# A change to a kernel

A Trainium2 kernel in raw Bass. Each change is traced through the code before it is run; then its result is given, and at the end why.

## The inputs

The reference program's inputs, by name, type and shape:

~~~text
L0_attn_a_x: float32 [1, 2048, 128]
L0_attn_a_Wq: float32 [128, 128]
L0_attn_a_Wk: float32 [128, 128]
L0_attn_a_Wv: float32 [128, 128]
L0_attn_b_Wq: float32 [128, 128]
L0_attn_b_bq: float32 [128]
L0_attn_b_Wk: float32 [128, 128]
L0_attn_b_bk: float32 [128]
L0_attn_b_Wv: float32 [128, 128]
L0_attn_b_bv: float32 [128]
L0_attn_b_Wp: float32 [128, 128]
L0_attn_b_bp: float32 [128]
L0_ffn_Wr: float32 [128, 8]
L0_ffn_br: float32 [8]
L0_ffn_W1: float32 [8, 128, 512]
L0_ffn_b1: float32 [8, 512]
L0_ffn_W2: float32 [8, 512, 128]
L0_ffn_b2: float32 [8, 128]
L1_attn_a_in_proj_w: float32 [512, 128]
L1_attn_a_conv_w: float32 [256, 1, 4]
L1_attn_a_conv_b: float32 [256]
L1_attn_a_x_proj_w: float32 [64, 256]
L1_attn_a_dt_proj_w: float32 [256, 64]
L1_attn_a_dt_proj_b: float32 [256]
L1_attn_a_A_log: float32 [256]
L1_attn_a_D: float32 [256]
L1_attn_a_out_proj_w: float32 [128, 256]
L1_attn_b_W_DQ: float32 [128, 32]
L1_attn_b_b_DQ: float32 [32]
L1_attn_b_W_UQ: float32 [32, 1024]
L1_attn_b_b_UQ: float32 [1024]
L1_attn_b_W_DKV: float32 [128, 32]
L1_attn_b_b_DKV: float32 [32]
L1_attn_b_W_UK: float32 [32, 1024]
L1_attn_b_b_UK: float32 [1024]
L1_attn_b_W_UV: float32 [32, 1024]
L1_attn_b_b_UV: float32 [1024]
L1_attn_b_W_QR: float32 [32, 256]
L1_attn_b_b_QR: float32 [256]
L1_attn_b_W_KR: float32 [128, 32]
L1_attn_b_b_KR: float32 [32]
L1_attn_b_W_O: float32 [1024, 128]
L1_attn_b_b_O: float32 [128]
L1_ffn_kernel: float32 [128, 128]
L1_ffn_bias: float32 [128]
L1_ffn_a: float32 [128, 16]
L1_ffn_b: float32 [16, 128]
L2_attn_a_W_in: float32 [128, 512]
L2_attn_a_conv_w: float32 [256, 1, 3]
L2_attn_a_conv_b: float32 [256]
L2_attn_a_W_B: float32 [256, 16]
L2_attn_a_W_C: float32 [256, 16]
L2_attn_a_A: float32 [16]
L2_attn_a_D: float32 [256]
L2_attn_a_W_out: float32 [256, 128]
L2_attn_b_wq: float32 [16, 128, 8]
L2_attn_b_bq: float32 [16, 1, 8]
L2_attn_b_wk: float32 [16, 128, 8]
L2_attn_b_bk: float32 [16, 1, 8]
L2_attn_b_wv: float32 [16, 128, 8]
L2_attn_b_bv: float32 [16, 1, 8]
L2_attn_b_wo: float32 [128, 128]
L2_attn_b_bo: float32 [128]
L2_ffn_wi: float32 [512, 128]
L2_ffn_bi: float32 [512]
L2_ffn_wo: float32 [128, 512]
L2_ffn_bo: float32 [128]
L2_ffn_lora_A: float32 [8, 16, 128]
L2_ffn_lora_B: float32 [8, 512, 16]
L2_ffn_gate_w: float32 [8, 128]
L2_ffn_gate_b: float32 [8]
L3_attn_a_Wq: float32 [128, 128]
L3_attn_a_Wk: float32 [128, 128]
L3_attn_a_Wv: float32 [128, 128]
L3_attn_a_Wkl: float32 [128, 128]
L3_attn_a_Wvl: float32 [128, 128]
L3_attn_a_haar_Wk: float32 [4, 8, 8]
L3_attn_a_haar_Wv: float32 [4, 8, 8]
L3_attn_a_haar_scale: float32 [4]
L3_attn_a_Wg: float32 [128, 256]
L3_attn_a_bg: float32 [128]
L3_attn_a_Wgo: float32 [1, 128]
L3_attn_a_bgo: float32 [1]
L3_attn_a_Wo: float32 [128, 128]
L3_attn_a_bo: float32 [128]
L3_attn_b_w_qkv: float32 [128, 384]
L3_attn_b_w_out: float32 [128, 128]
L3_attn_b_b_out: float32 [128]
L3_attn_b_mask_logits: float32 [5]
L3_ffn_gate_w: float32 [128, 8]
L3_ffn_gate_b: float32 [8]
L3_ffn_w1: float32 [8, 128, 512]
L3_ffn_b1: float32 [8, 512]
L3_ffn_w2: float32 [8, 512, 128]
L3_ffn_b2: float32 [8, 128]
~~~

## The kernel

This version passes the check below. Parts that the changes do not touch are left out, as marked.

~~~python
from contextlib import ExitStack
import numpy as np
import concourse.bass as bass
from concourse import mybir
F32 = mybir.dt.float32
BF16 = mybir.dt.bfloat16
ACT = mybir.ActivationFunctionType
ALU = mybir.AluOpType
AX = mybir.AxisListType
P = 128
T = 2048
D = 128
NT = T // P
CW = 512
NC = T // CW
# ... lines 16 to 18 left out
def chunk(c):
    return slice(c * CW, (c + 1) * CW)
def tile(i):
    return slice(i * P, (i + 1) * P)
class Chain:
    def __init__(self, eng, sem, base=0, at=0):
        self.eng, self.sem, self.base, self.n = eng, sem, base, at
    def link(self, ins):
        ins.then_inc(self.sem, 1)
        self.n += 1
        self.eng.wait_ge(self.sem, self.n + self.base)
class Stage:
    def __init__(self, g, name):
        self.nc, self.name, self.stack = g.nc, f"{g.stage_count}_{name}", ExitStack()
        g.stage_count += 1
    def __enter__(self):
        return self
    def __exit__(self, *e):
        return self.stack.__exit__(*e)
    def sem(self, name):
        return self.nc.alloc_semaphore(f"{self.name}_{name}")
    def sb(self, name, shape, dt=F32):
        return self.stack.enter_context(self.nc.sbuf_tensor(f"{self.name}_{name}", shape, dt))
    def ps(self, name, shape, dt=F32):
        return self.stack.enter_context(self.nc.psum_tensor(f"{self.name}_{name}", shape, dt))
class Job:
    def __init__(self, out, pairs, bias=None, func=None, table=None):
        self.out, self.pairs, self.bias, self.func, self.table = out, pairs, bias, func, table
# ... lines 47 to 53 stand in the diff
    with Stage(g, "norm") as st:
        back = [st.ps(f"back{i}", [P, CW]) for i in range(2)]
        head = [st.ps(f"head{i}", [P, CW]) for i in range(2)]
        fwd = [st.ps(f"fwd{i}", [P, CW]) for i in range(2)]
# ... lines 58 to 70 left out
        if heads is not None:
            jobs = heads.jobs
# ... lines 73 to 85 left out
        def evict_on_act(act, n):
            c, job, _who, _k = steps[n]
            act.wait_ge(summed, n + 1)
            act.activation(job.out[:, chunk(c)], ring[n % 4][0:job.out.shape[0], :], job.func or ACT.Identity,
                           bias=0.0 if job.bias is None else job.bias).then_inc(on_act, 1)
# ... lines 91 to 105 left out
        def first_part(act, n):
            if heads.turned is not None:
                act.wait_ge(turned, n + 1)
                act.activation(part(0, n), of(heads.rest, n), ACT.Identity).then_inc(first_done, 1)
            else:
                act.wait_ge(summed, n + 1)
                b = steps[n][1].bias
                act.activation(part(0, n), ring[n % 4][:], ACT.Identity, bias=0.0 if b is None else b).then_inc(first_done, 1)
# ... lines 114 to 125 left out
        def second_part(act, n):
            act.wait_ge(on_dve if heads.turned is None else first_less, n + 1)
            act.activation(part(1, n), of(heads.rest, n), ACT.Identity).then_inc(second_done, 1)
# ... lines 129 to 136 left out
        with nc.Block() as block:
            @block.tensor
            def _(pe):
# ... lines 140 to 145 left out
                def score_chunk(c):
                    wait_for_chunk(c)
                    if c == 0:
                        pe.wait_ge(router[2], 16)
# ... lines 150 to 207 left out
            def _(dve):
# ... lines 209 to 249 left out
                if not last:
# ... lines 251 to 288 left out
                    if router is not None:
                        dve.wait_ge(router[2], 16)
                        dve.wait_ge(logits_ready, NC)
                        dve.tensor_tensor(g.yT[:, 0:NT * E_N], head[0][:, 0:NT * E_N], router[1], ALU.add).then_inc(logits_done, 1)
            @block.gpsimd
            def _(pool):
                for c in range(NC if bias is not None else 0):
                    x = X[:, chunk(c)].rearrange("p (t d) -> p t d", d=D)
                    pool.tensor_tensor(x, x, bias.unsqueeze(1).to_broadcast([P, TPC, D]), ALU.add).then_inc(biased, 1)
# ... lines 298 to 324 left out
            def _(act):
# ... lines 326 to 329 left out
                def normalize(c):
# ... lines 331 to 333 left out
                    for k, i in enumerate(others(c)):
                        act.activation(centred[:, c % 2, tile(k)], X[:, tile(i)], ACT.Identity, bias=minus_mean[:, i:i + 1]).then_inc(centred_ready, 1)
# ... lines 336 to 338 left out
                    for k, i in enumerate(others(c)):
                        act.wait_ge(centred_ready, len(others(0)) * c + k + 1)
                        act.activation(xn[:, c % 2, tile(i % TPC)], centred[:, c % 2, tile(k)], ACT.Identity, scale=rstd[:, i:i + 1]).then_inc(act_xn_ready, 1)
                def turn_out(c):
                    act.wait_ge(fwd_ready, c + 1)
                    act.activation(nT[:, chunk(c)], fwd[c % 2][:], ACT.Identity).then_inc(nT_ready, 1)
                if not last:
# ... lines 346 to 354 left out
                    if jobs:
                        act.wait_ge(jobs_ready, 16)
# ... lines 357 to 363 left out
                    act.activation(nT[:, T - CW:T - HALF], tail[0][:, 0:HALF], ACT.Identity).then_inc(nT_ready, 1)
# ... lines 365 to 367 left out
                    if heads is not None and heads.turned is not None:
                        first_part(act, 0)
                        first_part(act, 1)
                    if heads is not None:
# ... lines 372 to 379 left out
                    for c in range(NC if heads is not None and heads.bv is None else 0):
                        act.wait_ge(v_ready, c + 1)
                        act.activation(heads.Vt[:, c * TPC:(c + 1) * TPC, :, 0:DH],
# ... lines 383 to 388 stand in the diff
                        sp.wait_ge(done, ITEMS - 1)
                        heads.rows.copy_queries(sp, a)
                        sp.wait_ge(done, ITEMS)
# ... lines 392 to 397 left out
def project(g, name, jobs, weights):
    nc = g.nc
    NB = 8
    with Stage(g, name) as st:
# ... lines 402 to 404 left out
        for c in range(NC):
            for job in jobs:
                who = "act" if job.func is not None or (len(steps) % 2 == 0) else "dve"
                count[who] += 1
                steps.append((c, job, who, count[who]))
        with nc.Block() as block:
            @block.tensor
            def _(pe):
                pe.wait_ge(weights, 16)
                for n, (c, job, _w, _k) in enumerate(steps):
# ... lines 415 to 417 left out
                    M = job.out.shape[0]
# ... lines 419 to 423 left out
            def _(act):
                act.wait_ge(weights, 16)
                for n, (c, job, who, _k) in enumerate(steps):
                    if who == "act":
                        act.wait_ge(summed, n + 1)
                        M = job.out.shape[0]
                        act.activation(job.out[:, chunk(c)], banks[n % NB][0:M, :], job.func or ACT.Identity,
                                       bias=0.0 if job.bias is None else job.bias).then_inc(on_act, 1)
            @block.vector
            def _(dve):
                dve.wait_ge(weights, 16)
                for n, (c, job, who, _k) in enumerate(steps):
                    if who == "dve":
                        dve.wait_ge(summed, n + 1)
                        M = job.out.shape[0]
# ... lines 439 to 443 left out
def first_attention(g):
    nc, nT, yT, W = g.nc, g.nT, g.yT, g.W
    with Stage(g, "running_sum") as st:
# ... lines 447 to 450 left out
        with nc.Block() as block:
            @block.tensor
            def _(pe):
                pe.wait_ge(g.loaded["L0a"], 16)
                for c in range(NC):
                    pe.matmul(banks[c][:], W["L0a_Wv"], nT[:, chunk(c)], start=True, stop=True).then_inc(v_ready, 1)
            @block.vector
            def _(dve):
                ch = Chain(dve, dve_done)
                ch.link(dve.memset(ones[:], 1.0))
                for c in range(NC):
                    dve.wait_ge(v_ready, c + 1)
                    ch.link(dve.tensor_tensor_scan(prefix[:, chunk(c)], ones[:], banks[c][:],
# ... lines 464 to 470 stand in the diff
NF = FFN // P
def split3(ch, dve, parts, value, rest):
    ch.link(dve.tensor_copy(parts[0], value))
    ch.link(dve.tensor_tensor(rest, value, parts[0], ALU.subtract))
# ... lines 475 to 520 stand in the diff
                def pick(sel, m):
                    ch.link(dve.tensor_reduce(m[:], v[:], AX.X, ALU.max))
                    ch.link(dve.tensor_tensor(eq[:], v[:], wide(m), ALU.is_equal))
                    ch.link(dve.tensor_tensor(eq[:], eq[:], order, ALU.mult))
                    ch.link(dve.tensor_reduce(cm[:], eq[:], AX.X, ALU.max))
                    ch.link(dve.tensor_tensor(sel[:], eq[:], wide(cm), ALU.is_equal))
# ... lines 527 to 540 stand in the diff
                    dve.wait_ge(act_out, 1)
                    ch.link(dve.tensor_scalar(tot[:], e2[:], 1.0, None, ALU.add))
                    ch.link(dve.reciprocal(tot[:], tot[:]))
# ... lines 544 to 555 stand in the diff
                    ch.link(dve.tensor_tensor(m1[:], m1[:], m2[:], ALU.add))
                    split3(ch, dve, [packed[:, :, 16 + k] for k in range(3)], m1[:], m2[:])
                dve.nop().then_inc(picks_ready, 1)
# ... lines 559 to 586 stand in the diff
                        sp.dma_start(wbuf[p][:], dram[bass.ds(k * (2 * P) + p * P, P), :]).then_inc(w_in[p], 16)
            @block.tensor
            def _(pe):
# ... lines 590 to 655 stand in the diff
HEADS, DH = 16, 8
PAIRS = 9
QK = PAIRS * DH
# ... lines 659 to 682 left out
def max_units(causal):
# ... lines 684 to 687 left out
    pairs = [(whole[4 + n], diagonal[(0, 8, 1, 9)[n]]) for n in range(4)]
    pairs += [(diagonal[low + at], diagonal[9 - low + at]) for low in (2, 3, 4) for at in (0, 8)]
    units = []
    while len(units) < 24:
        if len(units) in SINGLES:
# ... lines 693 to 740 left out
    rows = slice(h * DH, (h + 1) * DH)
# ... lines 742 to 748 left out
def head_loop(g, Vt, attnT, rows, causal):
# ... lines 750 to 754 left out
    units = max_units(causal)
    U = len(units)
    SB, PS = 3, 12
    AHEAD = 7 if causal else 8
    FIRST, WAIT = (0, 8) if causal else (AHEAD, 0)
    TURN = S - 7
# ... lines 761 to 764 left out
    N = HEADS * S
# ... lines 766 to 770 left out
    with Stage(g, "heads") as st:
# ... lines 772 to 807 left out
        with nc.Block() as block:
# ... lines 809 to 960 left out
            def _(act):
                def copy_max(h):
# ... lines 963 to 966 left out
                    act.activation(mT[h % 2][:], sps[e % SB][:, 0:P // 2].bitcast(BF16)[0:3 * NT, :], ACT.Identity).then_inc(ex_done, 1)
                def copy_out(h):
# ... lines 969 to 971 left out
                    act.activation(osb[h % 2][:], ops[:], ACT.Identity).then_inc(o_copied, 1)
                for n, t in enumerate(rows.twice):
                    act.activation(t[:], rows.q[n + 1][:], ACT.Identity, scale=2.0).then_inc(doubled, 1)
# ... lines 975 to 996 left out
            def _(dve):
# ... lines 998 to 1003 left out
                for i in range(2):
                    dve.memset(mx[i][:], -3e38).then_inc(dve_cleared, 1)
# ... lines 1006 to 1026 left out
                if causal:
                    dve.tensor_tensor(attnT[:, T // 2:], attnT[:, T // 2:], more, ALU.add).then_inc(z_joined, 1)
# ... lines 1029 to 1033 left out
def plain_attention(g):
    W, ready = g.W, g.loaded["L2b"]
    with ExitStack() as mem:
        Vt = mem.enter_context(g.nc.sbuf_tensor("L2b_v", [P, NT, HEADS, ROW], F32))
        rows = HeadRows(mem.enter_context(Stage(g, "head_rows")), SETS, TWICE, g.minus[0:3, :], True)
# ... lines 1039 to 1043 left out
        attnT = mem.enter_context(g.nc.sbuf_tensor("L2b_attnT", [P, T], F32))
        head_loop(g, Vt, attnT, rows, causal=False)
        residual_and_norm(g, [(attnT, W["L2b_wo"])], W["L2b_bo"], router=(W["L2f_gw"], W["L2f_gb"], g.loaded["L2f"]))
def rotary_attention(g):
    nc, W, ready = g.nc, g.W, g.loaded["L0b"]
    with ExitStack() as mem:
        Vt = mem.enter_context(nc.sbuf_tensor("L0b_v", [P, NT, HEADS, ROW], F32))
        rows = HeadRows(mem.enter_context(Stage(g, "head_rows")), SETS, TWICE, g.minus[0:3, :], True)
        with ExitStack() as inner:
            qT = inner.enter_context(nc.sbuf_tensor("L0b_qT", [P, T], F32))
            kT = inner.enter_context(nc.sbuf_tensor("L0b_kT", [P, T], F32))
            with Stage(g, "rotary") as st:
# ... lines 1056 to 1058 left out
                with nc.Block() as block:
                    @block.sync
                    def _(sp):
                        sp.dma_start(cos[:], g.big["rope_cos"]).then_inc(table_in, 16)
                        sp.dma_start(sin[:], g.big["rope_sin"]).then_inc(table_in, 16)
                residual_and_norm(g, *g.pending, jobs_ready=ready, tables_in=(table_in, 32), heads=Heads(rows, (qT, kT), [
                    Job(qT, [(W["L0b_Wq"], g.nT)], W["L0b_bq"], table=cos),
                    Job(qsw, [(W["L0b_Wqs"], g.nT)], W["L0b_bqs"], table=sin),
                    Job(kT, [(W["L0b_Wk"], g.nT)], W["L0b_bk"], table=cos),
# ... lines 1068 to 1074 stand in the diff
    with ExitStack() as mem:
        Vt = mem.enter_context(nc.sbuf_tensor("L3b_v", [P, NT, HEADS, ROW], F32))
        rows = HeadRows(mem.enter_context(Stage(g, "head_rows")), SETS, TWICE, g.minus[0:3, :], True)
        with ExitStack() as inner:
            qT = inner.enter_context(nc.sbuf_tensor("L3b_qT", [P, T], F32))
            kT = inner.enter_context(nc.sbuf_tensor("L3b_kT", [P, T], F32))
            with Stage(g, "filter") as st:
                basis, filt, mask = st.sb("basis", [P, N_FREQ, P]), st.sb("filt", [P, P]), st.sb("mask", [P, N_FREQ])
                filtered = [st.sb(f"filtered_{n}", [P, P]) for n in "qk"]
                basis_in, mask_ready, done, multiplied, kept = (st.sem(n) for n in ("basis_in", "mask_ready", "done", "multiplied", "kept"))
                with Stage(g, "filter_product") as product:
                    ps = product.ps("ps", [P, 2, P])
                    with nc.Block() as block:
                        @block.sync
                        def _(sp):
                            sp.dma_start(basis[:], g.big["filter_basis"].rearrange("p (f q) -> p f q", q=P)).then_inc(basis_in, 16)
                        @block.scalar
                        def _(act):
                            act.wait_ge(ready, 16)
                            act.activation(mask[:], W["L3b_mask"], ACT.Sigmoid).then_inc(mask_ready, 1)
# ... lines 1095 to 1102 left out
                        def _(dve):
# ... lines 1104 to 1106 left out
                            ch.link(dve.tensor_scalar(filt[:], basis[:, 0, :], mask[:, 0:1], None, ALU.mult))
                            for f in range(1, N_FREQ):
                                ch.link(dve.scalar_tensor_tensor(filt[:], basis[:, f, :], mask[:, f:f + 1], filt[:],
                                                                 ALU.mult, ALU.add))
                            dve.wait_ge(multiplied, 1)
                            for i in range(2):
                                dve.tensor_copy(filtered[i][:], ps[:, i, :]).then_inc(kept, 1)
                residual_and_norm(g, *g.pending, jobs_ready=ready, heads=Heads(rows, (qT, kT), [
# ... lines 1115 to 1121 stand in the diff
NBLK = T // BLK
def causal_scan_layer(g):
    nc, W, ready = g.nc, g.W, g.loaded["L1a"]
    K = 4
    with Stage(g, "mamba_mem") as mem:
# ... lines 1127 to 1130 left out
        with Stage(g, "in") as inner:
            xi = [inner.sb(f"xi{i}", [P, K - 1 + T]) for i in range(2)]
            acc = [inner.sb(f"acc{i}", [P, T]) for i in range(2)]
            residual_and_norm(g, *g.pending, jobs=[Job(xi[i][:, K - 1:], [(W["L1a_in"][:, i * P:(i + 1) * P], g.nT)]) for i in range(2)]
                    + [Job(z[i], [(W["L1a_in"][:, DI + i * P:DI + (i + 1) * P], g.nT)], None, ACT.Silu) for i in range(2)], jobs_ready=ready)
            causal_inputs(g, xi, acc, u, e)
        states = [g.nT, g.yT]
        clipped_scan(g, e, u_both, states)
        with Stage(g, "gate") as st:
# ... lines 1140 to 1149 left out
def causal_inputs(g, xi, acc, u, e):
    nc, W, ready = g.nc, g.W, g.loaded["L1a"]
    K = 4
    with Stage(g, "causal_in") as st:
# ... lines 1154 to 1164 left out
        with nc.Block() as block:
# ... lines 1166 to 1185 left out
            def _(act):
# ... lines 1187 to 1190 left out
                def silu(c):
                    for i in range(2):
                        act.wait_ge(taps, 2 * (K - 1) * c + 2 * (K - 2) + i + 1)
                        act.activation(u[i][:, chunk(c)], acc[i][:, chunk(c)], ACT.Silu,
                                       bias=W["L1a_convb"][:, i:i + 1]).then_inc(silu_done, 1)
                def copy_sizes(c):
                    for i in range(2):
# ... lines 1198 to 1200 left out
                        act.activation(acc[i][:, chunk(c)], dt_ps[n % len(dt_ps)][:], ACT.Identity,
                                       bias=W["L1a_dtb"][:, i:i + 1]).then_inc(dt_copied, 1)
# ... lines 1203 to 1206 left out
                act.activation(both[:], both_ps[:], ACT.Identity).then_inc(both_copied, 1)
# ... lines 1208 to 1222 left out
                for n, (c, i) in enumerate(steps):
                    act.wait_ge(tail_exp, n + 1)
                    act.activation(xi[i][:, chunk(c)], xi[i][:, chunk(c)], ACT.Ln, bias=1.0).then_inc(tail_ln, 1)
# ... lines 1226 to 1269 left out
def clipped_scan(g, e, u_both, states):
    nc = g.nc
    with Stage(g, "clipped") as st:
# ... lines 1273 to 1275 left out
        M = 2 * NBLK
        maps, tmp = (zero[:, 3 * i * M:3 * (i + 1) * M].rearrange("p (k i b) -> p k i b", k=3, i=2) for i in range(2))
# ... lines 1278 to 1343 left out
    nc, W, ready = g.nc, g.W, g.loaded["L1f"]
# ... lines 1345 to 1377 left out
def state_layer(g):
    nc, W, ready = g.nc, g.W, g.loaded["L2a"]
    K = 3
    with Stage(g, "ssm_mem") as mem:
# ... lines 1382 to 1388 left out
        with Stage(g, "scan") as st:
# ... lines 1390 to 1393 left out
            with nc.Block() as block:
                @block.scalar
                def _(act):
# ... lines 1397 to 1403 left out
                    for c in range(NC):
                        for i in range(2):
                            act.wait_ge(taps, 2 * (K - 1) * c + 2 * (K - 2) + i + 1)
                            act.activation(xc[i][:, chunk(c)], acc[i][:, chunk(c)], ACT.Silu,
                                           bias=W["L2a_convb"][:, i:i + 1]).then_inc(silu_done, 1)
# ... lines 1409 to 1437 left out
                def _(dve):
# ... lines 1439 to 1457 left out
                    def gate(c):
# ... lines 1459 to 1478 left out
def lora_experts(g):
    nc, nT, yT, W, ready = g.nc, g.nT, g.yT, g.W, g.loaded["L2f"]
    route(g, "pair")
    BANKS, UNITS = 3, NC * NF
    with Stage(g, "lora") as st:
        aps, eps, vps = st.ps("aps", [P, CW]), st.ps("eps", [P, CW]), st.ps("vps", [P, CW])
        hps = [st.ps(f"hps{i}", [P, CW]) for i in range(BANKS)]
# ... lines 1486 to 1488 left out
        hr = [[st.sb(f"hr{s}_{i}", [P, CW]) for i in range(2)] for s in range(2)]
# ... lines 1490 to 1494 left out
        with nc.Block() as block:
            @block.tensor
            def _(pe):
# ... lines 1498 to 1510 left out
                def base(u):
# ... lines 1512 to 1515 left out
                def first(u):
# ... lines 1517 to 1603 left out
MLA_H, DC, DK = 8, 32, 128
MLA_SCALE = 1.0 / float(np.sqrt(DK + DC))
KC = 2 * DC
def latent_attention(g):
    nc, W, ready, nT = g.nc, g.W, g.loaded["L1b"], g.nT
    with Stage(g, "mla_mem") as mem:
# ... lines 1610 to 1615 left out
        with Stage(g, "mla_loop_mem") as lm:
# ... lines 1617 to 1621 left out
            with Stage(g, "mla_prep") as st:
                vps = st.ps("vps", [P, NT, DC])
                gps = st.ps("gps", [DC + 1, MLA_H, DC])
# ... lines 1625 to 1681 left out
def latent_head_loop(g, cq, keys, mrow, minus, Vt, L, pc):
    nc = g.nc
    S = NT * 2
    U = NT * 2
    RING = 3
    SLOTS = 6
    SUMS = 4
    FIRST, LAST = SUMS + 2, 24
# ... lines 1690 to 1956 left out
    rows = slice(h * DH, (h + 1) * DH)
# ... lines 1958 to 1963 left out
LOCAL_SETS = 4
# ... lines 1965 to 1967 left out
    SETS4, AHEAD, TURN, N = LOCAL_SETS, 4, 1, HEADS * NC
# ... lines 1969 to 2157 left out
    act.activation(e, x, ACT.Relu, scale=-1.0).then_inc(low_ready, 1)
# ... lines 2159 to 2166 left out
CALLS = LEVELS + 1
STEPS = CALLS * NT
# ... lines 2169 to 2171 left out
def global_inputs(g, qp, qtok, ntok, Wc, w):
    nc, nT, W = g.nc, g.nT, g.W
# ... lines 2174 to 2179 left out
        (summed, turned, low_ready, exp_ready, rounded, q_done, n_copied, made, w_copied, q_turned, qtok_copied, share, share_exp) = (
            st.sem(n) for n in ("summed", "turned", "low_ready", "exp_ready", "rounded", "q_done", "n_copied", "made", "w_copied",
                                "q_turned", "qtok_copied", "share", "share_exp"))
# ... lines 2183 to 2237 left out
def linear_levels(g, qp, qtok, ntok, Wc, tri, means, own_head, fixed_in, glob):
    nc, nT = g.nc, g.nT
# ... lines 2240 to 2480 left out
def global_channels(g, glob_tok, local, glob, diff):
    nc = g.nc
    with Stage(g, "global_out") as st:
        back = [st.ps(f"back{c}", [P, CW]) for c in range(NC)]
        turned, copied, taken = st.sem("turned"), st.sem("copied"), st.sem("taken")
        with nc.Block() as block:
# ... lines 2487 to 2493 left out
            def _(act):
                for c in range(NC):
                    act.wait_ge(turned, c + 1)
                    act.activation(glob[:, chunk(c)], back[c][:], ACT.Identity).then_inc(copied, 1)
            @block.vector
            def _(dve):
                for c in range(NC):
                    dve.wait_ge(copied, c + 1)
                    dve.tensor_tensor(diff[:, chunk(c)], local[:, chunk(c)], back[c][:], ALU.subtract).then_inc(taken, 1)
def hale_attention(g):
    nc, nT, W, ready = g.nc, g.nT, g.W, g.loaded["L3a"]
    with Stage(g, "hale_mem") as mem:
        local = mem.sb("local", [P, T])
        with Stage(g, "hale_masks") as masks:
# ... lines 2508 to 2510 left out
            with Stage(g, "hale_qk") as st:
# ... lines 2512 to 2514 left out
                with nc.Block() as block:
                    @block.sync
                    def _(sp):
                        sp.dma_start(f[:].rearrange("p n t k -> p (n t k)"), g.big["local_masks"]).then_inc(mask_in, 16)
# ... lines 2519 to 2526 left out
        with Stage(g, "hale_global") as st:
# ... lines 2528 to 2530 left out
            qp, qtok, ntok, glob_tok, kl = (st.sb(n, [P, T]) for n in ("qp", "qtok", "ntok", "glob_tok", "kl"))
# ... lines 2532 to 2534 left out
            with nc.Block() as block:
                @block.sync
                def _(sp):
                    sp.dma_start(fixed[:], g.big["hale_fixed"]).then_inc(fixed_in, 16)
            global_inputs(g, qp, qtok, ntok, Wc, w)
            linear_levels(g, qp, qtok, ntok, Wc, tri, means, own_head, fixed_in, glob_tok)
            glob, hidden, alpha = ntok, qp, qtok
            global_channels(g, glob_tok, local, glob, kl)
            project(g, "gate_hidden", [Job(hidden, [(W["L3a_Wg"][:, 0:P], nT), (W["L3a_Wg"][:, P:2 * P], kl)], W["L3a_bg"], ACT.Silu)], ready)
            project(g, "gate", [Job(alpha, [(W["L3a_Wgo"], hidden)], W["L3a_bgo"], ACT.Sigmoid)], ready)
            with Stage(g, "mix") as mx:
                done = mx.sem("done")
                with nc.Block() as block:
                    @block.vector
                    def _(dve):
# ... lines 2550 to 2556 stand in the diff
           ("z", (MLA_H, T), F32), ("zr", (MLA_H, T), F32), ("pc", (2 * P, T), F32)]
def layout(a):
    groups = {}
    def put(group, name, rows):
        rows = np.asarray(rows)
# ... lines 2562 to 2567 left out
    def per_expert_row(v):
        return np.broadcast_to(np.tile(np.asarray(v), NT), (P, NT * E_N))
    for group, src, wr, br in (("L0f", "L0_ffn", "Wr", "br"), ("L3f", "L3_ffn", "gate_w", "gate_b")):
# ... lines 2571 to 2573 left out
    for n in ("wq", "wk", "wv"):
        put("L2b", f"L2b_{n}", a[f"L2_attn_b_{n}"].transpose(1, 0, 2).reshape(D, D))
# ... lines 2576 to 2669 left out
def local_masks():
# ... lines 2671 to 2673 left out
    before = p > w + (P - WINDOW)
    q, k = np.arange(P)[:, None], np.arange(WIDE)[None, :] - WINDOW
    window = (k <= q) & (k > q - WINDOW)
    first = window & (k >= 0)
# ... lines 2678 to 2726 left out
def shape_constants():
    c = {"ident": np.eye(P)}
    c["expert_order"] = np.broadcast_to(np.tile(E_N - np.arange(E_N), NT), (P, NT * E_N))
    c["pick24"] = np.tile(np.repeat(np.eye(E_N), P, axis=1), (3, 1))
# ... lines 2731 to 2736 left out
    pair = np.zeros((3 * P, 32))
# ... lines 2738 to 2746 left out
def build(nc, x_dram, group_dram, shapes, consts_dram, const_cols, big, out_dram, scratch):
    g = Globals()
    g.nc, g.out_dram, g.big, g.scratch, g.stage_count = nc, out_dram, big, scratch, 0
    with ExitStack() as ctx:
        def sb(name, shape, dt=F32):
            return ctx.enter_context(nc.sbuf_tensor(name, shape, dt))
        g.X, g.nT, g.yT = sb("X", [P, T]), sb("nT", [P, T]), sb("yT", [P, T])
        g.W, g.loaded, tiles = {}, {}, {}
        for group, members in shapes.items():
# ... lines 2756 to 2760 left out
            g.loaded[group] = ctx.enter_context(nc.semaphore(f"loaded_{group}"))
# ... lines 2762 to 2767 left out
        for name, rows, cols in const_cols:
            g.W[name] = consts[0:rows, at:at + cols]
            at += cols
        g.ident = g.W["ident"]
        g.x_loaded = ctx.enter_context(nc.semaphore("x_loaded"))
# ... lines 2773 to 2779 stand in the diff
        g.l1f_w, g.l1f_made = sb("l1f_w", [P, P]), False
        g.zeros_bf = sb("zeros_bf", [P, CW], BF16)
# ... lines 2782 to 2788 stand in the diff
            sp.dma_start(tiles[group][:, 0:cols], group_dram[group]).then_inc(g.loaded[group], 16)
        with nc.Block() as block:
            @block.vector
            def _(dve):
                dve.memset(g.zeros_bf[:], 0.0)
                dve.memset(g.minus[0:32, :], -2.0)
# ... lines 2795 to 2804 stand in the diff
                    dve.tensor_copy(t[0:32, :], g.W["pair"][:, i * P:(i + 1) * P])
# ... lines 2806 to 2812 stand in the diff
                sp.dma_start(consts[:], consts_dram).then_inc(g.const_loaded, 16)
                for group in shapes:
                    if group not in SUCCESSORS:
                        load_group(sp, group)
        g.last = False
        with nc.cleanup_on_exit():
            residual_and_norm(g, first=True)
# ... lines 2820 to 2829 left out
        with nc.Block() as block:
            @block.sync
            def _(sp):
                for group in shapes:
                    sp.wait_ge(g.loaded[group], 16)
def kernel(**inputs):
# ... lines 2836 to 2845 left out
    for group, members in layout(a).items():
        packed = np.zeros((P, sum(r.shape[1] for _, r in members)), np.float32)
        at = 0
        for _, rows in members:
# ... lines 2850 to 2854 left out
    packed = np.zeros((P, sum(v.shape[1] for v in consts.values())), np.float32)
# ... lines 2856 to 2861 left out
    big = {name: external(f"in_{name}", v) for name, v in big_arrays(a).items()}
# ... lines 2863 to 2867 left out
~~~

## The check

Each version is built for the chip and then run in the instruction-level simulator with its race detector on. The run must end, and the outputs must be finite and agree with the reference within bounds. A version can fail by a data race, a semaphore race, a deadlock, NaN or inf, wrong values, a read of memory that it has not written, or a refusal by the build. The simulator fills memory that was never written with NaN and refuses most reads of bytes that still belong to an earlier tile. The race detector takes semaphore waits and drains, with what follows from them, as order. Queue order serves between TensorE's matmuls and transposes, except in the row-tile case below; on another engine it does not order a compute instruction's write after an earlier compute instruction's read, whatever the distance. It also counts as data races, when nothing orders them, two engines on one PSUM bank and 32-partition quadrant, reads included; two matmuls from different row tiles of one tiling mode into one bank and quadrant; and two Pool instructions in which different Q7 cores both read or both write the same 16 partitions, the cores being counted from each operand's start partition. A wait on an engine's compute instruction covers its earlier compute instructions. Most reads of SBUF or PSUM bytes last written under another tensor's name are refused, padding included.

## Change 1, to the kernel above

~~~diff
--- before.py
+++ after.py
@@ -47,7 +47,7 @@
 class Heads:
     def __init__(self, rows, rest, jobs, Vt, Wv, bv=None, turned=None, task=None):
         self.rows, self.rest, self.jobs, self.turned, self.Vt, self.Wv, self.bv, self.task = rows, rest, jobs, turned, Vt, Wv, bv, task
-def residual_and_norm(g, pairs=None, bias=None, first=False, jobs=(), jobs_ready=None, tables_in=None, heads=None, router=None):
+def residual_and_norm(g, pairs=None, bias=None, first=False, jobs=(), jobs_ready=None, tables_in=None, heads=None, router=None, experts=None):
     last = g.last
     nc, X, yT, nT, ident = g.nc, g.X, g.yT, g.nT, g.ident
     HALF = CW // 2
@@ -383,6 +383,8 @@
                                        v_banks[c][:].rearrange("p (t h d) -> p t h d", t=TPC, d=DH), ACT.Identity).then_inc(v_done, 1)
             @block.sync
             def _(sp):
+                for p in range(2 if experts is not None else 0):
+                    sp.dma_start(g.wbuf[p][:], g.big[experts][p * P:(p + 1) * P, :]).then_inc(g.expert_in[p], 16)
                 if heads is not None:
                     heads.rows.fill_keys(sp)
                     for a, done in ((0, first_done), (2, third_done)):
@@ -464,7 +466,7 @@
                                                    0.0 if c == 0 else prefix[:, c * CW - 1:c * CW], ALU.mult, ALU.add))
                 ch.link(dve.tensor_scalar(yT[:], prefix[:], prefix[:, T - 1:T], -1e-9, ALU.subtract, ALU.mult))
                 ch.link(dve.tensor_tensor(yT[:], yT[:], prefix[:], ALU.add))
-    residual_and_norm(g, router=(g.W["L0f_Wr"], g.W["L0f_br"], g.loaded["L0f"]))
+    residual_and_norm(g, router=(g.W["L0f_Wr"], g.W["L0f_br"], g.loaded["L0f"]), experts="L0f_experts")
 E_N = 8
 SMALLEST = float(np.finfo(np.float32).tiny)
 FFN = 512
@@ -475,46 +477,73 @@
     ch.link(dve.tensor_copy(parts[1], rest))
     ch.link(dve.tensor_tensor(rest, rest, parts[1], ALU.subtract))
     ch.link(dve.tensor_copy(parts[2], rest))
-def route(g, mode):
+def route(g, mode, hidden=None):
     nc, W, v = g.nc, g.W, g.logits
-    rows = {"gates": 24, "mask": 8, "pair": 19}[mode]
+    rows = {"gates": 24, "mask": 24, "pair": 19}[mode]
     with Stage(g, "route") as st:
         turned = [st.ps(f"turned{i}", [rows, CW], BF16) for i in range(2)]
-        turned_f = [st.ps(f"turned_f{i}", [E_N, CW]) for i in range(2)]
+        turned_f = [st.ps(f"turned_f{i}", [E_N, CW]) for i in range(2 if mode == "gates" else 0)]
         eq, sel1, sel2, gate, tmp = (st.sb(n, [P, NT, E_N]) for n in ("eq", "sel1", "sel2", "gate", "tmp"))
         m1, m2, cm, e2, tot = (st.sb(n, [P, NT]) for n in ("m1", "m2", "cm", "e2", "tot"))
         packed = st.sb("packed", [P, NT, rows], BF16)
         order = W["expert_order"].rearrange("p (t e) -> p t e", e=E_N)
+        hps = [st.ps(f"hps{i}", [P, CW]) for i in range(4 if hidden is not None else 0)]
+        h_ready, h_taken = st.sem("h_ready"), st.sem("h_taken")
         dve_done, act_in, act_out = (st.sem(n) for n in ("dve_done", "act_in", "act_out"))
         picks_ready, turned_ready, copied, f_copied = (st.sem(n) for n in ("picks_ready", "turned_ready", "copied", "f_copied"))
-        need_f = mode != "pair"
+        units = NC * NF if hidden is not None else 0
+        FIRST, MORE = units // 2, units // 2 // NC
         def wide(m):
             return m[:].unsqueeze(2).to_broadcast([P, NT, E_N])
         with nc.Block() as block:
             @block.tensor
             def _(pe):
+                def hide(n):
+                    for u in n:
+                        c, f = divmod(u, NF)
+                        if u >= 4:
+                            pe.wait_ge(h_taken, u - 3)
+                        pe.matmul(hps[u % 4][:], g.wbuf[0][:, f * P:(f + 1) * P], g.nT[:, chunk(c)],
+                                  start=True, stop=True).then_inc(h_ready, 1)
+                if hidden is not None:
+                    pe.wait_ge(g.expert_in[0], g.expert_count + 16)
+                hide(range(FIRST))
                 pe.wait_ge(picks_ready, 1)
                 for c in range(NC):
                     if c >= 2:
                         pe.wait_ge(copied, c - 1)
-                        if need_f:
+                        if mode == "gates":
                             pe.wait_ge(f_copied, c - 1)
                     for i in range(TPC):
                         ins = pe.transpose(turned[c % 2][:, tile(i)], packed[:, c * TPC + i, :], g.ident_bf[:])
-                    if need_f:
+                    if mode == "gates":
                         for i in range(TPC):
                             ins = pe.transpose(turned_f[c % 2][:, tile(i)], gate[:, c * TPC + i, :], g.ident[:])
                     ins.then_inc(turned_ready, 1)
+                    hide(range(FIRST + MORE * c, FIRST + MORE * (c + 1)))
             @block.scalar
             def _(act):
+                def take(n):
+                    for u in n:
+                        b = FFN + NF * D + u % NF
+                        act.wait_ge(h_ready, u + 1)
+                        act.activation(hidden[:, u, :], hps[u % 4][:], ACT.Relu, bias=g.wbuf[0][:, b:b + 1]).then_inc(h_taken, 1)
                 act.wait_ge(act_in, 1)
                 if mode == "gates":
                     act.activation(e2[:], e2[:], ACT.Exp).then_inc(act_out, 1)
                 else:
                     act.activation(v[:], v[:], ACT.Exp).then_inc(act_out, 1)
-                for c in range(NC if need_f else 0):
-                    act.wait_ge(turned_ready, c + 1)
-                    act.activation(g.gateT_f[:, chunk(c)], turned_f[c % 2][:], ACT.Identity).then_inc(f_copied, 1)
+                if hidden is not None:
+                    act.wait_ge(g.expert_in[0], g.expert_count + 16)
+                take(range(FIRST))
+                for c in range(NC):
+                    if mode == "gates":
+                        act.wait_ge(turned_ready, c + 1)
+                        act.activation(g.gateT_f[:, chunk(c)], turned_f[c % 2][:], ACT.Identity).then_inc(f_copied, 1)
+                    elif mode == "mask":
+                        act.wait_ge(copied, c + 1)
+                        act.activation(g.gateT_f[:, chunk(c)], g.gateT[0:E_N, chunk(c)], ACT.Identity).then_inc(f_copied, 1)
+                    take(range(FIRST + MORE * c, FIRST + MORE * (c + 1)))
             @block.vector
             def _(dve):
                 ch = Chain(dve, dve_done)
@@ -527,14 +556,15 @@
                 if mode != "gates":
                     ch.link(dve.tensor_reduce(m1[:], v[:], AX.X, ALU.max))
                     dve.tensor_tensor(v[:], v[:], wide(m1), ALU.subtract).then_inc(act_in, 1)
+                    if mode == "mask":
+                        ch.link(dve.memset(packed[:, :, 8:], 0.0))
                     dve.wait_ge(act_out, 1)
                     ch.link(dve.tensor_reduce(tot[:], v[:], AX.X, ALU.add))
                     ch.link(dve.reciprocal(tot[:], tot[:]))
                     ch.link(dve.tensor_tensor(v[:], v[:], wide(tot), ALU.mult))
                     ch.link(dve.scalar_tensor_tensor(v[:], v[:], SMALLEST, v[:], ALU.is_ge, ALU.mult))
                 pick(sel1, m1)
-                ch.link(dve.tensor_scalar(tmp[:], sel1[:], -3e38, None, ALU.mult))
-                ch.link(dve.tensor_tensor(v[:], v[:], tmp[:], ALU.add))
+                ch.link(dve.scalar_tensor_tensor(v[:], sel1[:], -3e38, v[:], ALU.mult, ALU.add))
                 pick(sel2, m2)
                 if mode == "gates":
                     dve.tensor_tensor(e2[:], m2[:], m1[:], ALU.subtract).then_inc(act_in, 1)
@@ -544,12 +574,11 @@
                     ch.link(dve.tensor_tensor(e2[:], e2[:], tot[:], ALU.mult))
                     ch.link(dve.tensor_tensor(sel1[:], sel1[:], wide(tot), ALU.mult))
                     ch.link(dve.tensor_tensor(sel2[:], sel2[:], wide(e2), ALU.mult))
-                if need_f:
+                if mode == "gates":
                     ch.link(dve.tensor_tensor(gate[:], sel1[:], sel2[:], ALU.add))
-                if mode == "gates":
                     split3(ch, dve, [packed[:, :, 8 * k:8 * k + 8] for k in range(3)], gate[:], tmp[:])
                 elif mode == "mask":
-                    ch.link(dve.tensor_copy(packed[:], gate[:]))
+                    ch.link(dve.tensor_tensor(packed[:, :, 0:8], sel1[:], sel2[:], ALU.add))
                 else:
                     ch.link(dve.tensor_copy(packed[:, :, 0:8], sel1[:]))
                     ch.link(dve.tensor_copy(packed[:, :, 8:16], sel2[:]))
@@ -559,28 +588,30 @@
                 for c in range(NC):
                     dve.wait_ge(turned_ready, c + 1)
                     dve.tensor_copy(g.gateT[0:rows, chunk(c)], turned[c % 2][:]).then_inc(copied, 1)
-def experts(g, weights, name, b2, selector):
+def experts(g, mode, weights, name, b2, selector):
     nc, nT, yT = g.nc, g.nT, g.yT
     dram = g.big[name]
-    width = FFN + NF * D + NF
     STEPS = NC * NF
     TURN = 2 * STEPS
     SLOTS, LAG = 4, 2
-    with Stage(g, "experts") as st:
+    with ExitStack() as stages:
+        early = stages.enter_context(Stage(g, "early"))
+        hidden, g.gateT_f = early.sb("hidden", [P, STEPS, CW]), early.sb("gateT_f", [E_N, T])
+        route(g, mode, hidden)
+        st = stages.enter_context(Stage(g, "experts"))
+        w_in, base, wbuf = g.expert_in, g.expert_count, g.wbuf
+        g.expert_count += E_N // 2 * 16
         acc = [st.ps(f"acc{c}", [P, CW]) for c in range(NC)]
         hps = [st.ps(f"hps{i}", [P, CW]) for i in range(2)]
         gps = [st.ps(f"gps{i}", [P, CW]) for i in range(2)]
-        wbuf = [st.sb(f"wbuf{i}", [P, width]) for i in range(2)]
         hr = [st.sb(f"hr{i}", [P, CW]) for i in range(SLOTS)]
         hg = [st.sb(f"hg{i}", [P, CW]) for i in range(SLOTS)]
-        w_in = [st.sem(f"w_in{i}") for i in range(2)]
+        g_ready = st.sem("g_ready")
         h_ready, hr_ready, hg_ready, w2_done, acc_ready, y_done = (
             st.sem(n) for n in ("h_ready", "hr_ready", "hg_ready", "w2_done", "acc_ready", "y_done"))
         with nc.Block() as block:
             @block.sync
             def _(sp):
-                for p in range(2):
-                    sp.dma_start(wbuf[p][:], dram[p * P:(p + 1) * P, :]).then_inc(w_in[p], 16)
                 with sp.Fori(1, E_N // 2) as k:
                     for p in range(2):
                         sp.wait_ge(w2_done, k * TURN - TURN + STEPS * (p + 1))
@@ -590,66 +621,79 @@
                 pe.wait_ge(weights, 16)
                 for c in range(NC):
                     pe.matmul(acc[c][:], b2, g.gateT_f[:, chunk(c)], start=True, stop=False, skip_group_check=True)
-                with pe.Fori(0, E_N // 2) as k:
+                def pair(k, made):
                     for n in range(TURN + LAG):
                         if n < TURN:
                             p, c, f = n // STEPS, n // NF % NC, n % NF
                             w = wbuf[p]
-                            if c == 0 and f == 0:
-                                pe.wait_ge(w_in[p], k * 16 + 16)
+                            if c == 0 and f == 0 and n >= made:
+                                pe.wait_ge(w_in[p], k * 16 + base + 16)
                             if f == 0:
                                 if n >= 2 * NF:
                                     pe.wait_ge(hg_ready, k * TURN + (n - NF))
-                                pe.matmul(gps[n // NF % 2][:], selector[:, bass.ds(k * (2 * P) + p * P, P)],
-                                          g.gateT[:, chunk(c)], start=True, stop=True)
-                            if n >= 2:
-                                pe.wait_ge(hr_ready, k * TURN + (n - 1))
-                            pe.matmul(hps[n % 2][:], w[:, f * P:(f + 1) * P], nT[:, chunk(c)],
-                                      start=True, stop=True).then_inc(h_ready, 1)
+                                ins = pe.matmul(gps[n // NF % 2][:], selector[:, bass.ds(k * (2 * P) + p * P, P)],
+                                                g.gateT[:, chunk(c)], start=True, stop=True)
+                                if n < made:
+                                    ins.then_inc(g_ready, 1)
+                            if n >= made:
+                                if n >= made + 2:
+                                    pe.wait_ge(hr_ready, k * TURN + (n - 1 - STEPS))
+                                pe.matmul(hps[n % 2][:], w[:, f * P:(f + 1) * P], nT[:, chunk(c)],
+                                          start=True, stop=True).then_inc(h_ready, 1)
                         if n >= LAG:
                             m = n - LAG
                             p, c, f = m // STEPS, m // NF % NC, m % NF
                             pe.wait_ge(hg_ready, k * TURN + (m + 1))
                             pe.matmul(acc[c][:], wbuf[p][:, FFN + f * D:FFN + (f + 1) * D], hg[m % SLOTS][:],
                                       start=False, stop=False, skip_group_check=True).then_inc(w2_done, 1)
+                pair(0, STEPS)
+                with pe.Fori(1, E_N // 2) as k:
+                    pair(k, 0)
                 for c in range(NC):
                     pe.matmul(acc[c][:], g.zeros_bf[0:1, 0:P], g.zeros_bf[0:1, :], start=False, stop=True,
                               skip_group_check=True).then_inc(acc_ready, 1)
             @block.scalar
             def _(act):
-                with act.Fori(0, E_N // 2) as k:
-                    for n in range(TURN):
+                def pair(k, made):
+                    for n in range(made, TURN):
                         p, f = n // STEPS, n % NF
-                        act.wait_ge(h_ready, k * TURN + (n + 1))
-                        if n >= SLOTS:
+                        act.wait_ge(h_ready, k * TURN + (n + 1 - STEPS))
+                        if n >= made + SLOTS:
                             act.wait_ge(hg_ready, k * TURN + (n - SLOTS + 1))
                         if n % STEPS == 0:
-                            act.wait_ge(w_in[p], k * 16 + 16)
+                            act.wait_ge(w_in[p], k * 16 + base + 16)
                         b = FFN + NF * D + f
                         act.activation(hr[n % SLOTS][:], hps[n % 2][:], ACT.Relu,
                                        bias=wbuf[p][:, b:b + 1]).then_inc(hr_ready, 1)
+                pair(0, STEPS)
+                with act.Fori(1, E_N // 2) as k:
+                    pair(k, 0)
                 for c in range(0, NC, 2):
                     act.wait_ge(acc_ready, c + 1)
                     act.activation(yT[:, chunk(c)], acc[c][:], ACT.Identity).then_inc(y_done, 1)
             @block.vector
             def _(dve):
-                with dve.Fori(0, E_N // 2) as k:
+                def pair(k, made):
                     for n in range(TURN):
-                        dve.wait_ge(hr_ready, k * TURN + (n + 1))
+                        if n >= made:
+                            dve.wait_ge(hr_ready, k * TURN + (n + 1 - STEPS))
+                        elif n % NF == 0:
+                            dve.wait_ge(g_ready, n // NF + 1)
                         if n >= SLOTS:
                             dve.wait_ge(w2_done, k * TURN + (n - SLOTS + 1))
-                        dve.tensor_tensor(hg[n % SLOTS][:], hr[n % SLOTS][:], gps[n // NF % 2][:],
-                                          ALU.mult).then_inc(hg_ready, 1)
+                        h = hidden[:, n, :] if n < made else hr[n % SLOTS][:]
+                        dve.tensor_tensor(hg[n % SLOTS][:], h, gps[n // NF % 2][:], ALU.mult).then_inc(hg_ready, 1)
+                pair(0, STEPS)
+                with dve.Fori(1, E_N // 2) as k:
+                    pair(k, 0)
                 for c in range(1, NC, 2):
                     dve.wait_ge(acc_ready, c + 1)
                     dve.tensor_copy(yT[:, chunk(c)], acc[c][:]).then_inc(y_done, 1)
 def gated_experts(g):
-    route(g, "gates")
-    experts(g, g.loaded["L0f"], "L0f_experts", g.W["L0f_b2"], g.pick24)
+    experts(g, "gates", g.loaded["L0f"], "L0f_experts", g.W["L0f_b2"], g.pick24)
     g.pending = (None, None)
 def masked_experts(g):
-    route(g, "mask")
-    experts(g, g.loaded["L3f"], "L3f_experts", g.W["L3f_b2"], g.pick8)
+    experts(g, "mask", g.loaded["L3f"], "L3f_experts", g.W["L3f_b2"], g.pick24)
     g.pending = (None, None)
     if g.last:
         residual_and_norm(g)
@@ -1068,7 +1112,7 @@
                     Job(ksw, [(W["L0b_Wks"], g.nT)], W["L0b_bks"], table=sin)], Vt, W["L0b_Wv"], W["L0b_bv"], turned=(qsw, ksw)))
         attnT = mem.enter_context(nc.sbuf_tensor("L0b_attnT", [P, T], F32))
         head_loop(g, Vt, attnT, rows, causal=True)
-        residual_and_norm(g, [(attnT, W["L0b_Wp"])], W["L0b_bp"], router=(W["L0f_Wr"], W["L0f_br"], g.loaded["L0f"]))
+        residual_and_norm(g, [(attnT, W["L0b_Wp"])], W["L0b_bp"], router=(W["L0f_Wr"], W["L0f_br"], g.loaded["L0f"]), experts="L0f_experts")
 N_FREQ = DH // 2 + 1
 def filtered_attention(g):
     nc, W, ready = g.nc, g.W, g.loaded["L3b"]
@@ -1115,7 +1159,7 @@
                     Job(qT, [(filtered[0][:], g.nT)]), Job(kT, [(filtered[1][:], g.nT)])], Vt, W["L3b_wv"]))
         attnT = mem.enter_context(nc.sbuf_tensor("L3b_attnT", [P, T], F32))
         head_loop(g, Vt, attnT, rows, causal=False)
-        residual_and_norm(g, [(attnT, W["L3b_wout"])], W["L3b_bout"], router=(W["L3f_Wr"], W["L3f_br"], g.loaded["L3f"]))
+        residual_and_norm(g, [(attnT, W["L3b_wout"])], W["L3b_bout"], router=(W["L3f_Wr"], W["L3f_br"], g.loaded["L3f"]), experts="L3f_experts")
 DI = 256
 NEG_A_MIN, CLIP = 1e-6, 10000.0
 BLK = 32
@@ -2550,7 +2594,7 @@
                         ch = Chain(dve, done)
                         ch.link(dve.tensor_tensor(kl[:], kl[:], alpha[:], ALU.mult))
                         ch.link(dve.tensor_tensor(kl[:], kl[:], glob[:], ALU.add))
-            residual_and_norm(g, [(kl, W["L3a_Wo"])], W["L3a_bo"], router=(W["L3f_Wr"], W["L3f_br"], g.loaded["L3f"]))
+            residual_and_norm(g, [(kl, W["L3a_Wo"])], W["L3a_bo"], router=(W["L3f_Wr"], W["L3f_br"], g.loaded["L3f"]), experts="L3f_experts")
 SUBLAYERS = [first_attention, gated_experts, rotary_attention, gated_experts, causal_scan_layer, quantized_linear,
              latent_attention, quantized_linear, state_layer, lora_experts, plain_attention, lora_experts, hale_attention, masked_experts, filtered_attention, masked_experts]
 SCRATCH = [("q_parts", (5, P, T), BF16), ("k_parts", (3, P, T), BF16),
@@ -2773,7 +2817,6 @@
         g.out_done = ctx.enter_context(nc.semaphore("out_done"))
         g.const_loaded = ctx.enter_context(nc.semaphore("const_loaded"))
         g.ident_bf, g.pick24 = sb("ident_bf", [P, P], BF16), sb("pick24_bf", [P, E_N * P], BF16)
-        g.pick8 = sb("pick8_bf", [P, E_N * P], BF16)
         g.mask_q, g.mask_k = sb("mask_q_bf", [P, P], BF16), sb("mask_k_bf", [P, P], BF16)
         g.pair_rows = [sb(f"pair_rows{i}", [P, P], BF16) for i in range(2)]
         g.pair_sum = sb("pair_sum", [P, P], BF16)
@@ -2782,7 +2825,10 @@
         g.decay = sb("decay", [N_STATE, 1])
         g.logits = g.yT[:, 0:NT * E_N].rearrange("p (t e) -> p t e", e=E_N)
         g.minus = sb("minus", [35, FILL], BF16)
-        g.gateT, g.gateT_f = sb("gateT", [P, T], BF16), sb("gateT_f", [E_N, T])
+        g.gateT = sb("gateT", [P, T], BF16)
+        g.wbuf = [sb(f"expert_weights{i}", [P, FFN + NF * D + NF]) for i in range(2)]
+        g.expert_in = [ctx.enter_context(nc.semaphore(f"expert_in{i}")) for i in range(2)]
+        g.expert_count = 0
         cleared = ctx.enter_context(nc.semaphore("cleared"))
         def load_group(sp, group):
             cols = group_dram[group].shape[1]
@@ -2795,10 +2841,9 @@
                 dve.memset(g.minus[32:35, :], -1.0)
                 dve.memset(g.gateT[:], 0.0)
                 dve.memset(g.pick24[:], 0.0).then_inc(cleared, 1)
-                dve.memset(g.pick8[:], 0.0).then_inc(cleared, 1)
                 for t in (*g.pair_rows, g.pair_sum):
                     dve.memset(t[:], 0.0).then_inc(cleared, 1)
-                dve.wait_ge(cleared, 5)
+                dve.wait_ge(cleared, 4)
                 dve.wait_ge(g.const_loaded, 16)
                 dve.tensor_copy(g.ident_bf[:], g.ident)
                 for i, t in enumerate((*g.pair_rows, g.pair_sum)):
@@ -2806,7 +2851,6 @@
                 dve.tensor_copy(g.mask_q[:], g.W["mask_q"])
                 dve.tensor_copy(g.mask_k[:], g.W["mask_k"])
                 dve.tensor_copy(g.pick24[0:24, :], g.W["pick24"])
-                dve.tensor_copy(g.pick8[0:8, :], g.W["pick24"][0:8, :])
             @block.sync
             def _(sp):
                 sp.dma_start(g.X[:], x_dram).then_inc(g.x_loaded, 16)
~~~

### Trace

1. The hunks in order.
 - `residual_and_norm` gains `experts`; its SP stream loads `g.wbuf[0..1]` on `g.expert_in[p]`.
 - `first_attention`, `rotary_attention`, `filtered_attention` and `hale_attention` pass the name of their weights.
 - `route` gains `hidden`, four `hps` banks, `h_ready` and `h_taken`. Mask mode now packs 24 rows, and its `gateT_f` comes from `gateT`.
 - `route` fuses the mask-out of the first pick into one `scalar_tensor_tensor`.
 - `experts` opens an `early` stage (`hidden`, `gateT_f`), calls `route`, peels pair 0, and shifts the `h_ready`/`hr_ready` counts by STEPS. It adds `g_ready`.
 - `build` drops `pick8` and the global `gateT_f`, adds `wbuf`, `expert_in` and `expert_count`, and waits for `cleared` 4.

2. Prefetch and its counts. Can `expert_in` drift between layers? One layer puts on each semaphore one 16 from the prefetch and three from `sp.Fori(1, E_N // 2)`, 64 in all; `g.expert_count += E_N // 2 * 16` is 64. `route` runs before that addition and waits for `g.expert_count + 16`; `base` is taken before it too. In the second layer base is 64 and the first wait is 80. The last wait at k=3 is `3*16 + base + 16` = base+64. All four expert layers follow one of the four calls that pass `experts`, so each has its prefetch. Counts agree.

3. Can the prefetch overwrite weights still read, or a later load meet an earlier wait? The prefetch is in a block after the previous expert layer's block, whose PE and ACT work has ended. Inside, the k=1 load of `wbuf[0]` waits `w2_done` 16. By then all W2 reads of pair 0, p=0 are done, and W1 and the biases of `wbuf[0]` were read in `route`'s block. The p=1 load waits 32; ACT's biases feed `hr_ready`, then `hg_ready`, then `w2_done`, so those reads are covered. Both PE and ACT wait for base+16 on `expert_in[0]` in `route`, before any k=1 increment. At k=2, `w2_done` 48 implies both engines met their k=1 wait. Each wait has one possible set of increments.

4. `route` with hidden units: units = 16, FIRST = 8, MORE = 2. PE issues u=0..3, then u=4 waits `h_taken` 1, which means unit 0 has left bank 0; u=7 waits 4. Does PE at u=4 deadlock against ACT, which first waits `act_in`? DVE reaches `act_in` from logits alone, ACT does its Exp, then `take(0..7)` frees the banks. DVE meanwhile gets `act_out` and raises `picks_ready`; it needs nothing from `hide`.
 At c=0 PE transposes, then hides 8 and 9 (u=8 waits `h_taken` 5, given by the first eight). ACT in gates waits `turned_ready` 1, copies, takes 8 and 9. At c=2 PE waits `copied` 1 and `f_copied` 1; ACT's copy 0 precedes take(8). At c=3 it waits 2; ACT's copy 1 follows take(9), whose matmul was issued already. In mask ACT waits `copied` c+1, from DVE, which waits only `turned_ready`. No cycle; the last take is u=15.

5. PSUM in `route`. Gates has 2 `turned` + 2 `turned_f` + 4 `hps`. The two `turned` tensors are 1 KiB each: do they share a bank? At c=1 PE writes `turned[1]` with no wait while DVE may copy `turned[0]`; in the passing version that would be a bank race, so each has its own bank. The total is 8 banks, which fits exactly. Mask has 6, pair 2. In `experts`, 4 + 2 + 2 = 8 after `route`'s stage has closed.

6. Mask data. `packed[:, :, 8:]` is zeroed by a linked memset, and 0:8 gets `sel1 + sel2` through a linked `tensor_tensor` with bf16 output. The sum is 0 or 1, exact, and elementwise rather than a reduction. All 24 rows are written before the transposes. `pick24` sums rows e, 8+e and 16+e; the latter two are zero. Rows 24 upwards of `pick24` are zero against finite `gateT`. `gateT_f` copies `gateT[0:E_N]` after `copied` c+1; ACT reads bf16 SBUF, legal. The fused op computes `sel1 * -3e38 + v`, the same value, in place over one access pattern.

7. PE of pair 0, made = 16. n=0: `gps[0]`, `g_ready` 1. n=2: m=0 waits `hg_ready` 1; DVE n=0 needs only `g_ready` 1. n=4: `gps[1]`, `g_ready` 2. n=8 waits `hg_ready` 4, the last use of `gps[0]`. n=12 gives `g_ready` 4, and DVE's last wait, at n=12, is for 4. n=16 waits `expert_in[1]` base+16, then `hg_ready` 12, then issues `gps[0]` and hidden unit 16 into `hps[0]`. n=18 waits `hr_ready` 18-1-16 = 1: unit 16 is read out. n=33 waits `hg_ready` 32.
 Is `gps` ordered for DVE at n=16, with no `g_ready`? It waits `hr_ready` 1, from `h_ready` 1, from a matmul issued after the `gps` one; the Trainium skill's TensorE page states that matmuls complete in program order. Closed.

8. The loop at k=1, made = 0. PE n=0 reuses `hps[0]`, last read for n=30; the `hg_ready` 32 wait covers it. n=2 waits 32+2-17 = 17: pair 0 made 16, so 17 is this pair's n=0. ACT n=0 waits `h_ready` 17, DVE n=0 waits `hr_ready` 17. At k=3, n=31, DVE waits 96+32-16 = 112 = 16 + 3*32, the total.
 Slots: ACT in pair 0 writes n=16..19 into fresh `hr`; n=20 waits `hg_ready` 17. At k=1 n=0 its `h_ready` 17 follows PE's `hg_ready` 32. DVE's `hg[0]` at k=1 is ordered after W2 of m=28 through the same chain, since that matmul precedes. A negative constant in a register wait already stands in SP's `k * TURN - TURN`.

9. Space. The globals change by +2*4112 - 2048 - 8192 = -2016 bytes. Expert layers now hold 32768 + 8192 + 16384 = 57344 beside them. The rotary stage holds four job outputs, two tables and `Vt` beside its head rows and the norm buffers, by their use about as much or more; no overflow is indicated.

10. Initialisation. `hidden` is written for all 16 units and `gateT_f` for all four chunks under the new names before `experts`' block. `cleared` gets 1 + 3 = 4, matching the wait. Pair mode has empty `hps` and `turned_f`, and its ranges are empty.

11. Weighing. No fault was met. The riskiest new access is the peeled DVE read of `gps` beside `hidden`; `dve.wait_ge(g_ready, n // NF + 1)` closes it, and the `n - 1 - STEPS` shifts agree at the loop seam. Remaining doubt is in the lines left out and builder checks. The forecast is a pass.

Verdict before the run: it passes the check (chance of passing: 87 in 100).

### Result

The version passed the check.

## Why change 1 passed

A near version deadlocked:

~~~text
DeadlockException: Deadlock detected!
simulate(): machine quiescent with 44 timeline(s) still parked — deadlock:
  core 0 I-564: parked on SemWait { wait: SyncWait { sync_type: semaphore, id: 115, ant_name: Some("expert_in0"), wait_mode: sem_ge_imm, wait_value: Some(16), wait_reg: None }, receive_overhead_ns: 29 }
  core 0 I-634: parked on SemWait { wait: SyncWait { sync_type: semaphore, id: 115, ant_name: Some("expert_in0"), wait_mode: sem_ge_imm, wait_value: Some(16), wait_reg: None }, receive_overhead_ns: 4 }
[cut]
~~~

From that version to this one:

~~~diff
--- before.py
+++ after.py
@@ -467,5 +467,5 @@
                 ch.link(dve.tensor_scalar(yT[:], prefix[:], prefix[:, T - 1:T], -1e-9, ALU.subtract, ALU.mult))
                 ch.link(dve.tensor_tensor(yT[:], yT[:], prefix[:], ALU.add))
-    residual_and_norm(g, router=(g.W["L0f_Wr"], g.W["L0f_br"], g.loaded["L0f"]))
+    residual_and_norm(g, router=(g.W["L0f_Wr"], g.W["L0f_br"], g.loaded["L0f"]), experts="L0f_experts")
 E_N = 8
 SMALLEST = float(np.finfo(np.float32).tiny)
~~~

The change moves the first load of expert weights out of `experts`: the removed SP lines `sp.dma_start(wbuf[p][:], dram[p * P:(p + 1) * P, :])` stood before the `Fori`. Their replacement is in `residual_and_norm`, under `for p in range(2 if experts is not None else 0)`, so it runs only when a caller passes `experts=`. In `route`, both PE and ACT now wait `g.expert_in[0], g.expert_count + 16` before the first hidden unit.

`SUBLAYERS` has four expert layers of this kind: two `gated_experts`, two `masked_experts`. Each is preceded by one call that names its weights: `first_attention`, `rotary_attention`, `hale_attention`, `filtered_attention`.

The near version lacks `experts="L0f_experts"` in `first_attention` only. The message shows two waits parked on `expert_in0` at `wait_value: Some(16)`. With `g.expert_count` 0, 16 is the first expert layer's wait; likely the two are those of PE and ACT in `route`. The other loads of `wbuf` all come after this `route`: those in SP's `Fori(1, E_N // 2)`, which also need `w2_done`, and the prefetches for the three later layers. So nothing could raise the semaphore.

The rule comes from the code: every wait needs an increment that is issued without it.

On a chip. No chip run of this version is shown, and a pass in the simulator leaves that open.

The trace in hindsight. The forecast was right. Step 2 decided it: "All four expert layers follow one of the four calls that pass `experts`, so each has its prefetch", with 64 per layer on each semaphore and waits of 16, then 80. The near version breaks exactly that pairing.

Step 9 is right in "The globals change by +2*4112 - 2048 - 8192 = -2016 bytes". FFN + NF*D + NF is 512 + 512 + 4 = 1028 columns, 4112 bytes; 2*4112 = 8224, less 10240, is indeed -2016, so the sum stands. Its claim on the rotary stage was a guess from left-out lines; the pass settles that the build found space. Step 5's bank count rested on an inference about how the builder places PSUM tensors, which the pass also bears out.

To carry over. When a change moves a load from the stage that uses it into an earlier routine behind an optional argument, list every use of the load and check that the call before each one passes that argument.
